# A change to a kernel

A Trainium2 kernel in raw Bass. Each change is traced through the code before it is run; then its result is given, and at the end why.

## The reference

~~~python
import numpy as np
import jax
import jax.numpy as jnp
def _softmax(x, axis=-1):
    return jax.nn.softmax(x, axis=axis)
def _gelu(x):
    return jax.nn.gelu(x, approximate=True)
def _silu(x):
    return jax.nn.silu(x)
def _sigmoid(x):
    return jax.nn.sigmoid(x)
def _layernorm(x, axis=-1, eps=1e-05):
    m = jnp.mean(x, axis=axis, keepdims=True)
    v = jnp.var(x, axis=axis, keepdims=True)
    return (x - m) / jnp.sqrt(v + eps)
def _scatter_add(tgt, idx, src, axis=0):
    return tgt.at[idx].add(src)
def _segment_sum(src, seg, n):
    return jax.ops.segment_sum(src, seg, n)
kernel_name = 'mk_adj_preln_d1_adj_r2_48ab88'
def setup_inputs(seed: int=0):
    np.random.seed(seed)
    _w = jnp.asarray
    def _rec_inputs():
        import jax
        import jax.numpy as jnp
        _gk = jax.random.key(seed)
        x = -0.0005207 + 1.001 * jax.random.normal(jax.random.fold_in(_gk, 1), (8192, 128), jnp.float32)
        _w = (1.0 + jnp.arange(8192, dtype=jnp.float32)) ** (-0.5)
        _w = _w / _w.mean()
        _pij = jnp.clip(0.00195312 * _w[:, None] * _w[None, :], 0.0, 1.0)
        _a = jax.random.uniform(jax.random.fold_in(_gk, 2), (8192, 8192)) < _pij
        adj = _a.astype(jnp.int32)
        return (x, adj)
    x, adj = _rec_inputs()
    def _L0_gnn_setup():
        import jax, jax.numpy as jnp
        import numpy as np
        ALPHA = 0.2
        NEG_INF = -9000000000000000.0
        key = jax.random.key(seed)
        k1, k2, k3, k4 = jax.random.split(key, 4)
        N, F_in, F_out = (4096, 128, 128)
        x = jax.random.normal(k1, (N, F_in), dtype=jnp.float32)
        adj = jax.random.randint(k2, (N, N), 0, 2, dtype=jnp.int32)
        W = jax.random.normal(k3, (F_in, F_out), dtype=jnp.float32) * (1.0 / np.sqrt(F_in))
        a = jax.random.normal(k4, (2 * F_out, 1), dtype=jnp.float32) * 0.05
        return {'x': x, 'adj': adj, 'W': W, 'a': a}
    _L0_gnn_all = _L0_gnn_setup()
    _L0_gnn_in = {k: v for k, v in _L0_gnn_all.items() if k in ('W', 'a')}
    del _L0_gnn_all
    return {'x': x, 'adj': adj, 'L0_gnn_W': _L0_gnn_in['W'], 'L0_gnn_a': _L0_gnn_in['a']}
def reference(x, adj, L0_gnn_W, L0_gnn_a):
    import jax
    import jax.numpy as jnp
    def _L0_gnn_ref(x, adj, W, a):
        import jax, jax.numpy as jnp
        import numpy as np
        ALPHA = 0.2
        NEG_INF = -9000000000000000.0
        h = x @ W
        F_out = h.shape[1]
        a1 = a[:F_out, 0]
        a2 = a[F_out:, 0]
        s1 = h @ a1
        s2 = h @ a2
        e = jax.nn.leaky_relu(s1[:, None] + s2[None, :], negative_slope=ALPHA)
        scores = jnp.where(adj > 0, e, NEG_INF)
        attention = jax.nn.softmax(scores, axis=1)
        h_prime = attention @ h
        return jax.nn.elu(h_prime)
    h = jnp.maximum(_layernorm(x, axis=-1), 0.0)
    x = x + _L0_gnn_ref(h, adj, L0_gnn_W, L0_gnn_a)
    return x
_drawn_inputs = setup_inputs
def setup_inputs(seed=0):
    import zlib
    import numpy as np
    out = dict(_drawn_inputs(seed))
    spreads = {}
    factors = {}
    for name, (base, spread) in spreads.items():
        noise = np.random.default_rng([zlib.crc32(name.encode()), seed]).standard_normal(out[name].shape)
        drawn = base * np.exp(spread * noise) if base else spread * noise
        out[name] = jnp.asarray(drawn.astype(out[name].dtype))
    for name, factor in factors.items():
        out[name] = (out[name] * factor).astype(out[name].dtype)
    return out
~~~

## The kernel

This version passes the check below. Parts that the changes do not touch are left out, as marked.

~~~python
import concourse.bass as bass
from concourse import mybir
from contextlib import ExitStack
dt = mybir.dt
ALU = mybir.AluOpType
ACT = mybir.ActivationFunctionType
AX = mybir.AxisListType
RMAX = bass.bass_isa.ReduceOp.max
ALPHA = 0.2
EPS = 1e-5
PLUS, MINUS = 0x20, 0x10
NOEDGE = PLUS | MINUS
# ... lines 13 to 15 left out
def build(nc, x, adj, W, a, out):
    N, F = x.shape
    P = 128
    NB = N // P
    NQ = 4
    QC = N // NQ
    NH = 2
    CC = QC // NH
    NS = 4
    NT = CC // 128
    NK = 4
    NJ = NH * NT * NK
    NI = NB // 2
    CH = 2 * NH
    R = F + 1
    CW = CC // 4
    G = NJ // NK
    XP = 4
    GP = G // XP
# ... lines 35 to 40 left out
    with ctx:
        def sb(name, shape, d):
            return ctx.enter_context(nc.sbuf_tensor(name, shape, d))
        def bank(name):
            return ctx.enter_context(nc.psum_tensor(name, [P, 512], f32))
        def sem(name):
            return ctx.enter_context(nc.semaphore(name))
# ... lines 48 to 50 left out
        minus = sb("minus", [P, NH, NS * CW], u32)
        plus = sb("plus", [P, NH, NS * CW], u32)
        uv = sb("uv", [P, NJ, 4 * R], f16)
        s2row = sb("s2row", [P, QC], f32)
        s1bias = sb("s1bias", [P, NB, NS], f32)
# ... lines 56 to 60 left out
        scaled_plus = sb("scaled_plus", [P, 2, 2 * R], f32)
        both = sb("both", [P, 2, 2 * R], f32)
        sums = sb("sums", [P, 2, R], f32)
        empty = sb("empty", [P, 2], f32)
        den = sb("den", [P, 2], f32)
        rden = sb("rden", [P, 2], f32)
        rscale = sb("rscale", [P, 2], f32)
        ident = sb("ident", [P, P], f32)
        ones = sb("ones", [P, P], f32)
        w_sb = sb("w_sb", [P, F], f32)
# ... lines 71 to 84 stand in the diff
        zmax = sb("zmax", [P, 3, NB], f32)
        hn = sb("hn", [P, 4, NQ, F], f32)
        slot_words = NS * CC
        raw_slot = [raw[:, q * slot_words:(q + 1) * slot_words].rearrange("p (s c) -> p s c", s=NS)
                    for q in range(CH)]
        uv_flat = uv[:, :, :].rearrange("p j c -> p (j c)")
        x_sb = uv_flat[:, 0:2 * NB * F].bitcast(f32).rearrange("p (m g f) -> p m g f", g=NQ, f=F)
        low_start = 3 * NJ // 4 * 4 * R
        hn_t_low = uv_flat[:, low_start:low_start + N].bitcast(f32).rearrange("p (m n) -> p m n", n=NK * P)
        hn_t = [hn_t_low[:, m, :] for m in range(G // 2)] + [hn_t_high[:, m, :] for m in range(G // 2)]
# ... lines 95 to 111 stand in the diff
        acc_minus = [bank(f"acc_minus{i}") for i in range(2)]
# ... lines 113 to 120 stand in the diff
        ident_ready = sem("ident_ready")
        ones_ready = sem("ones_ready")
        weights_step = sem("weights_step")
        pe_weights = sem("pe_weights")
        bound_root = sem("bound_root")
# ... lines 126 to 140 stand in the diff
        s2max_ready = sem("s2max_ready")
        bexp_ready = sem("bexp_ready")
        aexp_ready = sem("aexp_ready")
        mean_step = sem("mean_step")
        mean_mm = sem("mean_mm")
        rstd_ready = sem("rstd_ready")
        s2_part = sem("s2_part")
# ... lines 148 to 159 left out
        masks_ready = sem("masks_ready")
        chunk_summed = sem("chunk_summed")
# ... lines 162 to 182 left out
        def load_x(eng, i, quarters):
            for g in quarters:
                eng.dma_start(x_sb[:, GP * i:GP * (i + 1), g, :], x_quarters[g, :, GP * i:GP * (i + 1), :])\
                    .then_inc(x_landed[i], 16)
        def by_set(group):
# ... lines 188 to 193 stand in the diff
            return gr // 2 + 1
        def low_part(eng, gr, w):
            lo = uv[:, NK * gr:NK * gr + NK, 2 * R * w + R:2 * R * w + R + F]
            hi = uv[:, NK * gr:NK * gr + NK, 2 * R * w:2 * R * w + F]
            return eng.tensor_tensor(lo, uv32[:, gr % 2, w, :, :], hi, ALU.subtract)
        @block.sync
        def _(sp):
            sp.dma_start(w_sb[:, :], W).then_inc(w_landed, 16)
            for i in range(2):
                sp.dma_start(a_sb[:, i:i + 1], a[i * F:(i + 1) * F, :]).then_inc(w_landed, 16)
# ... lines 204 to 213 left out
            sp.wait_ge(low_pool, lows_pool(G - 1))
            sp.wait_ge(low_dve, lows_dve(G - 1))
# ... lines 216 to 223 left out
            sp.dma_start(out_tiles[:, NB - 4:NB - 2, :], result[:, :, :]).then_inc(result_stored, 16)
            sp.dma_start(xres[:, :, :], x_tiles[:, NB - 2:NB, :]).then_inc(xres_landed, 16)
            sp.wait_ge(result_ready, NI)
            sp.dma_start(out_tiles[:, NB - 2:NB, :], result[:, :, :]).then_inc(result_stored, 16)
            sp.wait_ge(result_stored, 16 * NI)
        @block.gpsimd
        def _(pool):
            pool.memset(ident[:, :], 0.0).then_inc(ident_ready, 1)
            pool.wait_ge(ident_ready, 1)
# ... lines 233 to 255 stand in the diff
                for w in range(1 + gr % 2):
                    pool.wait_ge(high_ready, 2 * gr + w + 1)
                    low_part(pool, gr, w).then_inc(low_pool, 1)
        @block.scalar
        def _(act):
            def edge_bytes(n, q, load=None, first=False):
                c = CH * n + q
                slot = q % 2
                if load is not None:
                    act.wait_ge(noedge_dve, c - 1)
                    act.wait_ge(noedge_act, c - 1)
                    load_adj(act, *load, (2, 3))
                act.wait_ge(adj_landed[q], 64 * n + 64)
                if not first:
                    act.wait_ge(code_turned, c - 1)
                act.activation(noedge[:, slot, S_DVE * CC:].bitcast(dt.int8),
                               raw_slot[q][:, S_DVE:, :].rearrange("p s c -> p (s c)"),
                               ACT.Sign, scale=2.0, bias=small[:, 7:8]).then_inc(noedge_act, 1)
            def signs(n, q, groups):
                h, slot = half(n, q), q % 2
                for s in groups:
                    act.activation(code[:, slot, s * CC:(s + 1) * CC], s2row[:, h * CC:(h + 1) * CC],
                                   ACT.Sign, bias=s1bias_at(n, q, s)).then_inc(signs_ready, 1)
# ... lines 279 to 284 left out
            def scale_plus(pair, par):
                first = isinstance(pair, int) and pair == 0
                act.wait_ge(chunk_summed, CH * pair + (3 + par if first else NH * par + NH))
                act.wait_ge(pair_factors, pair + 1)
                act.activation(scaled_plus[:, par, :], acc_plus[par][:, 0:2 * R], ACT.Copy,
                               scale=a_now[:, par:par + 1]).then_inc(plus_scaled, 1)
            def fetch_factors(pair):
                act.activation(a_now[:, :], a_plus[:, bass.ds(2 * pair, 2)], ACT.Copy)\
# ... lines 293 to 296 left out
            def root(i):
                part = slice(i * NB // XP, (i + 1) * NB // XP)
                act.wait_ge(var_ready, i + 1)
                act.activation(ln[:, 2, part], ln[:, 1, part], ACT.Sqrt).then_inc(root_ready, 1)
            def normalise(gr):
# ... lines 302 to 319 stand in the diff
                act.activation(s2row[:, 512 * i:512 * (i + 1)].rearrange("p (m b k) -> p m k b", k=NK, b=32),
# ... lines 321 to 362 stand in the diff
            signs(0, 2, (0,))
            high_parts(6)
            signs(0, 2, (1, 2, 3))
            high_parts(7)
            high_parts(8)
            edge_bytes(0, 3, load=(1, 1))
            signs(0, 3, (0,))
            high_parts(9)
            signs(0, 3, (1, 2))
            high_parts(10)
            signs(0, 3, (3,))
            act.wait_ge(s2_step, 6)
            act.activation(a_plus[:, :], zmax[:, 1, :], ACT.Exp).then_inc(aexp_ready, 1)
            act.activation(a_minus[:, :], zmax[:, 2, :], ACT.Exp).then_inc(aexp_ready, 1)
# ... lines 377 to 404 left out
            act.wait_ge(plus_scaled, NB - 2)
            fetch_factors(NI - 1)
            scale_plus(NI - 1, 0)
            scale_plus(NI - 1, 1)
            elu_exponential(NI - 1)
# ... lines 410 to 416 stand in the diff
                ins.then_inc(stats_step, 1)
                dve.wait_ge(stats_step, step[0])
            def variances(i):
                part = slice(i * NB // XP, (i + 1) * NB // XP)
                dve.wait_ge(x_landed[i], 16 * NQ)
                for b in range(i * NB // XP, (i + 1) * NB // XP):
                    ins = dve.bn_stats(stats[:, b, :], x_sb[:, b // NQ, b % NQ, :])
                after(ins)
                mean_e, m2_e = stats[:, part, 1], stats[:, part, 2]
                mean_o, m2_o = stats[:, part, 4], stats[:, part, 5]
                dve.tensor_tensor(ln[:, 3, part], mean_e, mean_o, ALU.add)
                dve.tensor_tensor(ln[:, 4, part], mean_e, mean_o, ALU.subtract)
                after(dve.tensor_tensor(ln[:, 5, part], m2_e, m2_o, ALU.add))
                dve.tensor_scalar(ln[:, 0, part], ln[:, 3, part], 0.5, None, ALU.mult)
                dve.tensor_scalar(ln[:, 5, part], ln[:, 5, part], 1.0 / F, EPS, ALU.mult, ALU.add)
                after(dve.tensor_tensor(ln[:, 6, part], ln[:, 4, part], ln[:, 4, part], ALU.mult))
                dve.scalar_tensor_tensor(ln[:, 1, part], ln[:, 6, part], 0.25, ln[:, 5, part],
                                         ALU.mult, ALU.add).then_inc(var_ready, 1)
            def inverse_roots(i):
                part = slice(i * NB // XP, (i + 1) * NB // XP)
                dve.wait_ge(root_ready, i + 1)
                after(dve.reciprocal(ln[:, 3, part], ln[:, 2, part]))
                after(dve.tensor_tensor(ln[:, 4, part], ln[:, 3, part], ln[:, 3, part], ALU.mult))
                after(dve.tensor_tensor(ln[:, 5, part], ln[:, 4, part], ln[:, 1, part], ALU.mult))
                after(dve.tensor_scalar(ln[:, 6, part], ln[:, 5, part], -0.5, 1.5, ALU.mult, ALU.add))
                after(dve.tensor_tensor(ln[:, 7, part], ln[:, 6, part], ln[:, 3, part], ALU.mult))
                dve.scalar_tensor_tensor(ln[:, 3, part], ln[:, 0, part], -1.0, ln[:, 7, part],
                                         ALU.mult, ALU.mult).then_inc(rstd_ready, 1)
            def evacuate(groups):
                for gr in groups:
                    dve.wait_ge(turned, gr + 1)
                    dve.tensor_scalar(by_set(hn_t[gr]), by_node(work[gr % 4]), 0.0, None, ALU.max, ALU.add,
                                      accum_out=colsum[:, gr:gr + 1]).then_inc(evac_dve, 1)
# ... lines 450 to 478 stand in the diff
                    dve.tensor_scalar(uv[:, sets, 2 * R * w + F], bexp[:, w, sets], FP16_TOP, None,
                                      ALU.mult).then_inc(den_ready, 1)
                dve.wait_ge(den_ready, 4 * h + 2)
                for w in range(2):
                    dve.scalar_tensor_tensor(uv[:, sets, 2 * R * w + R + F], bexp[:, w, sets], FP16_TOP,
# ... lines 484 to 497 stand in the diff
                dve.wait_ge(adj_landed[q], 64 * n + 64)
                if not first:
                    dve.wait_ge(code_ready, c - 1)
                dve.tensor_scalar(noedge[:, slot, 0:S_DVE * CC],
                                  raw_slot[q][:, 0:S_DVE, :].rearrange("p s c -> p (s c)"),
                                  0.0, float(NOEDGE), ALU.is_le, ALU.mult).then_inc(noedge_dve, 1)
            def codes(n, q):
                c = CH * n + q
                slot = q % 2
                dve.wait_ge(noedge_dve, c + 1)
                dve.wait_ge(noedge_act, c + 1)
                dve.wait_ge(signs_ready, NS * c + NS)
                dve.scalar_tensor_tensor(code_words[slot], code_words[slot], MINUS4, noedge_words[slot],
                                         ALU.bitwise_xor, ALU.bitwise_or).then_inc(code_ready, 1)
            def masks(n, q, first=False):
                c = CH * n + q
                slot = q % 2
                dve.wait_ge(code_ready, c + 1)
                if not first:
                    dve.wait_ge(chunk_summed, c - 1)
                dve.transpose(minus[:, slot, :].rearrange("p (t s a) -> p s t a", s=NS, a=32),
                              code_words[slot].rearrange("p (s t b) -> p s t b", s=NS, b=32))\
                    .then_inc(code_turned, 1)
                dve.wait_ge(code_turned, c + 1)
                dve.tensor_scalar(plus[:, slot, :], minus[:, slot, :], PLUS4, PLUS4,
                                  ALU.bitwise_and, ALU.bitwise_xor).then_inc(masks_ready, 1)
                dve.tensor_scalar(minus[:, slot, :], minus[:, slot, :], MINUS4, MINUS4,
                                  ALU.bitwise_and, ALU.bitwise_xor).then_inc(masks_ready, 1)
# ... lines 526 to 529 left out
            def add_minus(b, par):
                dve.wait_ge(plus_scaled, b + 1)
                dve.scalar_tensor_tensor(both[:, par, :], acc_minus[par][:, 0:2 * R], a_minus[:, bass.ds(b, 1)],
                                         scaled_plus[:, par, :], ALU.mult, ALU.add).then_inc(both_added, 1)
                dve.wait_ge(both_added, b + 1)
                dve.tensor_tensor(sums[:, par, :], both[:, par, 0:R], both[:, par, R:2 * R],
                                  ALU.add).then_inc(sums_ready, 1)
            def finish(pair):
                base = FINISH_STEPS * pair
                dve.wait_ge(sums_ready, 2 * pair + 2)
                dve.tensor_scalar(empty[:, :], sums[:, :, F], 0.0, None, ALU.is_equal).then_inc(finish_step, 1)
                dve.scalar_tensor_tensor(den[:, :], sums[:, :, F], 0.0, sums[:, :, F],
                                         ALU.is_equal, ALU.add).then_inc(finish_step, 1)
# ... lines 543 to 545 left out
                dve.tensor_scalar(rscale[:, :], rden[:, :], h_bound[:, :], None, ALU.mult).then_inc(finish_step, 1)
                dve.wait_ge(finish_step, base + 4)
                for par in range(2):
                    dve.tensor_scalar(fallback[:, par, :], mean_h[:, :], empty[:, par:par + 1], None,
                                      ALU.mult).then_inc(finish_step, 1)
                dve.wait_ge(finish_step, base + 6)
                for par in range(2):
                    ins = dve.scalar_tensor_tensor(y[:, par, :], sums[:, par, 0:F], rscale[:, par:par + 1],
                                                   fallback[:, par, :], ALU.mult, ALU.add)
                ins.then_inc(finish_step, 1)
                dve.wait_ge(finish_step, base + 7)
                dve.tensor_scalar(ymin[:, :, :], y[:, :, :], 0.0, None, ALU.min).then_inc(finish_step, 1)
            def finish_elu(pair):
                base = FINISH_STEPS * pair
                dve.wait_ge(elu_exp, pair + 1)
                dve.tensor_scalar(yexp[:, :, :], yexp[:, :, :], -1.0, None, ALU.add).then_inc(finish_step, 1)
                dve.wait_ge(finish_step, base + 9)
                dve.scalar_tensor_tensor(elu1[:, :, :], y[:, :, :], 0.0, yexp[:, :, :],
                                         ALU.max, ALU.add).then_inc(finish_step, 1)
                dve.wait_ge(finish_step, base + 10)
                dve.wait_ge(xres_landed, 16 * pair + 16)
            def put_result(pair, first=False):
                if not first:
                    dve.wait_ge(result_stored, 16 * pair)
# ... lines 570 to 622 stand in the diff
            dve.wait_ge(bscaled_ready, 2)
            def scaled_factors(gr):
                dve.wait_ge(h_mm, gr + 1)
# ... lines 626 to 629 left out
                h4 = work[gr % 4][:, :].rearrange("p (k f) -> p k f", k=NK)
                for w in range(2):
                    factor = bscaled[:, w, NK * gr:NK * gr + NK].rearrange("p (k o) -> p k o", o=1)\
                        .to_broadcast([P, NK, F])
                    dve.tensor_tensor(uv32[:, gr % 2, w, :, :], h4, factor, ALU.mult).then_inc(uv32_ready, 1)
            def low(gr):
                dve.wait_ge(high_ready, 2 * gr + 2)
# ... lines 637 to 658 stand in the diff
            scaled_factors(7)
            dve.wait_ge(h_mm, G // 2)
            denominators(1)
            codes(0, 2)
            scaled_factors(8)
            low(8)
            masks(0, 2)
            scaled_factors(9)
            edge_bytes(0, 3)
# ... lines 668 to 681 left out
            dve.tensor_scalar(a_minus[:, :], a_minus[:, :], MINUS_RESCALE, None, ALU.mult).then_inc(aexp_ready, 1)
# ... lines 683 to 698 left out
            iteration(1, first=True)
            with dve.Fori(2, NI) as n:
                iteration(n)
            add_minus(NB - 1, 1)
            finish(NI - 1)
            finish_elu(NI - 1)
            put_result(NI - 1)
        @block.tensor
        def _(pe):
# ... lines 708 to 735 stand in the diff
                for k in range(NK):
                    ins = pe.matmul(work[gr % 4][:, P * k:P * (k + 1)], hn_t[gr][:, P * k:P * (k + 1)],
# ... lines 738 to 762 stand in the diff
                     for i in range(2)]
            minus8 = [minus[:, i, :].bitcast(dt.float8e4).rearrange("p (t i k) -> p t k i", t=NT, k=NK)
                      for i in range(2)]
            def products(par, slot, gr):
                for k in range(NK):
                    j = NK * gr + k
                    ends = dict(start=(j == 0), stop=(j == NJ - 1))
                    pe.matmul(acc_plus[par][:, 0:2 * R], plus8[slot][:, gr % NT, k, :], uv[:, j, 0:2 * R], **ends)
                    ins = pe.matmul(acc_minus[par][:, 0:2 * R], minus8[slot][:, gr % NT, k, :],
                                    uv[:, j, 2 * R:4 * R], **ends)
                return ins
            def chunk(n, q):
                pe.wait_ge(masks_ready, 2 * CH * n + 2 * q + 2)
                pe.ldweights(uv[:, 0, 0:P], tile_position=(0, 0))
# ... lines 777 to 798 stand in the diff
                        pe.wait_ge(both_added, 2 * n + q // NH - 1)
                    chunk(n, q)
_INS = ['x', 'adj', 'L0_gnn_W', 'L0_gnn_a']
# ... lines 802 to 816 left out
~~~

## The check

Each version is built for the chip and then run in the instruction-level simulator with its race detector on. The run must end, and the outputs must be finite and agree with the reference within bounds. A version can fail by a data race, a semaphore race, a deadlock, NaN or inf, wrong values, a read of memory that it has not written, or a refusal by the build. The simulator fills memory that was never written with NaN and refuses most reads of bytes that still belong to an earlier tile.

## Change 1, to the kernel above

~~~diff
--- before.py
+++ after.py
@@ -71,14 +71,12 @@
         w_t = sb("w_t", [P, F], f32)
         w_sq = sb("w_sq", [P, F], f32)
         a_sb = sb("a_sb", [P, 2], f32)
-        wa2_rep = sb("wa2_rep", [P, 32], f32)
+        wa_rep = sb("wa_rep", [P, 2, 32], f32)
         colsum = sb("colsum", [P, G], f32)
         colmean = sb("colmean", [P, 1], f32)
         colmean_rep = sb("colmean_rep", [P, P], f32)
         s1col = sb("s1col", [P, NB], f32)
         small = sb("small", [P, 12], f32)
-        wa1_row = sb("wa1_row", [P, F], f32)
-        a1_rep = sb("a1_rep", [P, P], f32)
         hn_t_high = sb("hn_t_high", [P, G // 2, NK * P], f32)
         bexp = sb("bexp", [P, 2, NJ], f32)
         bscaled = sb("bscaled", [P, 2, NJ], f32)
@@ -95,17 +93,12 @@
         uv32 = hn[:, :, :, :].rearrange("p (i w) k f -> p i w k f", w=2)
         fallback, y, ymin, yexp, elu1, xres, result = [
             hn[:, i // 2, 2 * (i % 2):2 * (i % 2) + 2, :] for i in range(7)]
-        early = minus[:, :, :].rearrange("p i c -> p (i c)").bitcast(f32)
-        s1_terms = early[:, 0:NQ * F].rearrange("p (g f) -> p g f", f=F)
-        sel = early[:, NQ * F:2 * NQ * F].rearrange("p (s g a) -> p s g a", s=NS, g=NQ)
-        ln = early[:, 2 * NQ * F:2 * NQ * F + 8 * NB].rearrange("p (i b) -> p i b", b=NB)
-        stats = early[:, 2 * NQ * F + 8 * NB:2 * NQ * F + 14 * NB].rearrange("p (b i) -> p b i", i=6)
-        between = uv_flat[:, low_start - 2 * N // 4:low_start].bitcast(f32)
-        s1_half = between[:, 0:NQ * 64].rearrange("p (g f) -> p g f", f=64)
-        s1_product = between[:, NQ * 64:NQ * 64 + F]
-        s1_folded = between[:, N // 8:N // 4].rearrange("p (m g f) -> p m g f", g=NQ, f=32)
-        s2_turned = plus[:, :, :].rearrange("p h c -> p (h c)").bitcast(f32)\
-            .rearrange("p (j a) -> p j a", a=32)
+        early = uv_flat[:, low_start - N // 2:low_start].bitcast(f32)
+        sel = early[:, 0:NQ * P].rearrange("p (g q a) -> p g q a", g=NQ, q=NQ)
+        ln = early[:, NQ * P:NQ * P + 8 * NB].rearrange("p (i b) -> p i b", b=NB)
+        stats = early[:, NQ * P + 8 * NB:NQ * P + 14 * NB].rearrange("p (b i) -> p b i", i=6)
+        s1_turned = early[:, NQ * P + 14 * NB:NQ * P + 22 * NB].rearrange("p (t a) -> p t a", a=32)
+        s2_turned = uv_flat[:, 0:2 * NJ * 32].bitcast(f32).rearrange("p (j a) -> p j a", a=32)
         noedge_words = [noedge[:, h, :].bitcast(u32) for h in range(NH)]
         code_words = [code[:, h, :].bitcast(u32) for h in range(NH)]
         acc_plus = [bank(f"acc_plus{i}") for i in range(2)]
@@ -113,8 +106,9 @@
         work = [bank(f"work{i}") for i in range(4)]
         s2_ps = acc_plus
         s1b_ps = acc_minus[0][:, 0:NS * NB]
-        mean_ps = acc_minus[0][:, NS * NB:NS * NB + F]
+        s1_ps = acc_minus[1]
         misc_ps = acc_minus[1]
+        mean_ps = acc_minus[1][:, 0:F]
         x_landed = [sem(f"x_landed{i}") for i in range(XP)]
         w_landed = sem("w_landed")
         adj_landed = [sem(f"adj_landed{q}") for q in range(CH)]
@@ -126,15 +120,18 @@
         stats_step = sem("stats_step")
         var_ready = sem("var_ready")
         root_ready = sem("root_ready")
-        hn_ready = sem("hn_ready")
+        hn_act = sem("hn_act")
+        centred = sem("centred")
+        hn_pool = sem("hn_pool")
         turned = sem("turned")
         evac_dve = sem("evac_dve")
         evac_act = sem("evac_act")
-        s1_step = sem("s1_step")
-        s1_product_done = sem("s1_product_done")
-        s1_summed = sem("s1_summed")
-        s1b_mm = sem("s1b_mm")
+        s1_mm = sem("s1_mm")
+        s1_transposed = sem("s1_transposed")
+        s1_spread_mm = sem("s1_spread_mm")
         s1bias_ready = sem("s1bias_ready")
+        s1col_ready = sem("s1col_ready")
+        minus_one = sem("minus_one")
         s2_mm = sem("s2_mm")
         s2_copied = sem("s2_copied")
         s2_step = sem("s2_step")
@@ -188,6 +185,8 @@
             return group.rearrange("f (k g b) -> f k g b", k=NK, g=NQ)
         def by_node(bank_):
             return bank_[:, :].rearrange("f (g b k) -> f k g b", g=NQ, k=NK)
+        def by_quarter(row, i):
+            return row.rearrange("p (g t) -> p g t", g=NQ)[:, :, NK * XP * i:NK * XP * (i + 1)]
         def lows_pool(gr):
             return gr + 1 + (gr + 1) // 2
         def lows_dve(gr):
@@ -233,23 +232,22 @@
             pool.affine_select(out=ident[:, :], in_=ident[:, :], compare_op=ALU.not_equal, fill=1.0,
                                base=0, pattern=[[-1, P]], channel_multiplier=1).then_inc(ident_ready, 1)
             pool.wait_ge(ident_ready, 2)
-            for s in range(NS):
-                for g in range(NQ):
-                    pool.tensor_copy(sel[:, s, g, :], ident[:, 32 * s:32 * s + 32]).then_inc(ident_ready, 1)
-            pool.wait_ge(weights_step, 6)
-            row = wa1_row[:, :].rearrange("p (o f) -> p o f", o=1).to_broadcast([P, NQ, F])
-            for i in range(G // 2):
-                gr = 2 * i + 1
-                pool.wait_ge(hn_ready, gr + 1)
+            for g in range(NQ):
+                for q in range(NQ):
+                    pool.tensor_copy(sel[:, g, q, :], ident[:, 32 * g:32 * g + 32]).then_inc(ident_ready, 1)
+            for i in range(XP):
+                gr = GP * i + GP - 1
+                part = slice(NQ * gr, NQ * gr + NQ)
+                def along(row):
+                    return ln[:, row, part].rearrange("p (g o) -> p g o", o=1).to_broadcast([P, NQ, F])
+                pool.wait_ge(rstd_ready, i + 1)
                 if i:
-                    pool.wait_ge(s1_step, 3 * i)
-                pool.tensor_tensor(s1_terms[:, :, :], hn[:, gr % 4, :, :], row, ALU.mult).then_inc(s1_step, 1)
-                pool.wait_ge(s1_step, 3 * i + 1)
-                pool.tensor_tensor(s1_half[:, :, :], s1_terms[:, :, 0:64], s1_terms[:, :, 64:128], ALU.add)\
-                    .then_inc(s1_step, 1)
-                pool.wait_ge(s1_step, 3 * i + 2)
-                pool.tensor_tensor(s1_folded[:, i, :, :], s1_half[:, :, 0:32], s1_half[:, :, 32:64], ALU.add)\
-                    .then_inc(s1_step, 1)
+                    pool.wait_ge(turned, gr - 3)
+                pool.tensor_tensor(hn[:, gr % 4, :, :], x_sb[:, gr, :, :], along(0), ALU.subtract)\
+                    .then_inc(centred, 1)
+                pool.wait_ge(centred, i + 1)
+                pool.tensor_tensor(hn[:, gr % 4, :, :], hn[:, gr % 4, :, :], along(7), ALU.mult)\
+                    .then_inc(hn_pool, 1)
             pool.wait_ge(s2_step, 1)
             pool.partition_all_reduce(small[:, 1:2], small[:, 0:1], P, RMAX).then_inc(s2max_ready, 1)
             for gr in range(G):
@@ -302,18 +300,14 @@
                 act.wait_ge(rstd_ready, gr // GP + 1)
                 if gr >= 4:
                     act.wait_ge(turned, gr - 3)
-                    if gr % 2:
-                        act.wait_ge(s1_step, 3 * (gr // 2 - 2) + 1)
-                    else:
-                        act.wait_ge(s1_product_done, 2 * gr - 4)
                 for g in range(NQ):
                     b = NQ * gr + g
-                    ins = act.activation(hn[:, gr % 4, g, :], x_sb[:, gr, g, :], ACT.Relu,
+                    ins = act.activation(hn[:, gr % 4, g, :], x_sb[:, gr, g, :], ACT.Identity,
                                          scale=ln[:, 7, b:b + 1], bias=ln[:, 3, b:b + 1])
-                ins.then_inc(hn_ready, 1)
+                ins.then_inc(hn_act, 1)
             def evacuate(gr):
                 act.wait_ge(turned, gr + 1)
-                act.activation(by_set(hn_t[gr]), by_node(work[gr % 4]), ACT.Copy,
+                act.activation(by_set(hn_t[gr]), by_node(work[gr % 4]), ACT.Relu,
                                accum_out=colsum[:, gr:gr + 1]).then_inc(evac_act, 1)
             def s2_rows(i):
                 act.wait_ge(s2_mm, i + 1)
@@ -321,42 +315,43 @@
                                s2_ps[i % 2][:, :].rearrange("p (m k b) -> p m k b", k=NK, b=32),
                                ACT.Copy).then_inc(s2_copied, 1)
             root(0)
-            act.wait_ge(weights_step, 5)
-            act.activation(small[:, 3:4], small[:, 2:3], ACT.Sqrt, scale=float(F)).then_inc(bound_root, 1)
             for gr in range(G):
-                normalise(gr)
-                if gr % GP == GP - 2 and gr // GP + 1 < XP:
-                    root(gr // GP + 1)
+                if gr % GP == GP - 1:
+                    if gr // GP + 1 < XP:
+                        root(gr // GP + 1)
+                else:
+                    normalise(gr)
+                if gr == 3:
+                    act.wait_ge(weights_step, 4)
+                    act.activation(small[:, 3:4], small[:, 2:3], ACT.Sqrt, scale=float(F)).then_inc(bound_root, 1)
                 if gr >= 2 and gr % 2:
                     evacuate(gr - 2)
                 if gr in (9, 13):
                     s2_rows(gr // 4 - 2)
+            act.wait_ge(minus_one, 1)
+            edge_bytes(0, 0, first=True)
             evacuate(G - 1)
             s2_rows(2)
+            act.wait_ge(s1bias_ready, 1)
+            signs(0, 0, (0, 1))
             s2_rows(3)
+            signs(0, 0, (2, 3))
             def high_parts(gr):
                 for w in range(2):
                     act.wait_ge(uv32_ready, 2 * gr + w + 1)
                     act.activation(uv[:, NK * gr:NK * gr + NK, 2 * R * w:2 * R * w + F],
                                    uv32[:, gr % 2, w, :, :], ACT.Copy).then_inc(high_ready, 1)
-            act.wait_ge(s1bias_ready, 1)
-            edge_bytes(0, 0, first=True)
-            act.wait_ge(s2_copied, 4)
-            act.wait_ge(s1bias_ready, 2)
-            signs(0, 0, (0, 1))
             act.wait_ge(s2_step, 3)
             act.activation(bexp[:, 0, :], s2_turned[:, :, 0], ACT.Exp, bias=small[:, 4:5]).then_inc(bexp_ready, 1)
             act.activation(bexp[:, 1, :], s2_turned[:, :, 0], ACT.Exp, bias=small[:, 5:6],
                            scale=ALPHA).then_inc(bexp_ready, 1)
             high_parts(0)
-            signs(0, 0, (2, 3))
+            edge_bytes(0, 1, first=True)
             high_parts(1)
-            edge_bytes(0, 1, first=True)
-            signs(0, 1, (0,))
+            signs(0, 1, (0, 1))
             high_parts(2)
-            signs(0, 1, (1, 2))
+            signs(0, 1, (2, 3))
             high_parts(3)
-            signs(0, 1, (3,))
             high_parts(4)
             high_parts(5)
             edge_bytes(0, 2, load=(1, 0))
@@ -410,7 +405,7 @@
         @block.vector
         def _(dve):
             dve.memset(ones[:, :], 1.0).then_inc(ones_ready, 1)
-            dve.memset(small[:, 7:8], -1.0).then_inc(s1bias_ready, 1)
+            dve.memset(small[:, 7:8], -1.0).then_inc(minus_one, 1)
             step = [0]
             def after(ins):
                 step[0] += 1
@@ -450,29 +445,40 @@
             def weights():
                 dve.wait_ge(w_landed, 48)
                 dve.tensor_tensor(w_sq[:, :], w_sb[:, :], w_sb[:, :], ALU.mult).then_inc(weights_step, 1)
-                dve.wait_ge(ones_ready, 1)
-                dve.tensor_scalar(a1_rep[:, :], ones[:, :], a_sb[:, 0:1], None, ALU.mult).then_inc(weights_step, 1)
                 dve.wait_ge(pe_weights, 1)
                 dve.tensor_copy(w_t[:, :], misc_ps[:, 0:F]).then_inc(weights_step, 1)
-                dve.wait_ge(pe_weights, 4)
-                dve.tensor_scalar(wa2_rep[:, :], ones[:, 0:32], misc_ps[:, 128:129], None, ALU.mult)\
-                    .then_inc(weights_step, 1)
+            def weights_end():
+                dve.wait_ge(ones_ready, 1)
+                dve.wait_ge(pe_weights, 3)
+                for i in range(2):
+                    ins = dve.tensor_scalar(wa_rep[:, i, :], ones[:, 0:32], misc_ps[:, 128 + i:129 + i], None,
+                                            ALU.mult)
+                ins.then_inc(weights_step, 1)
                 dve.reduce_max(small[:, 2:3], misc_ps[:, 256:256 + F], AX.X).then_inc(weights_step, 1)
-                dve.tensor_copy(wa1_row[:, :], misc_ps[:, 384:384 + F]).then_inc(weights_step, 1)
             def bound():
                 dve.wait_ge(bound_root, 1)
                 dve.tensor_scalar(h_bound[:, :], small[:, 3:4], 1e-30, None, ALU.max).then_inc(weights_step, 1)
-                dve.wait_ge(weights_step, 7)
+                dve.wait_ge(weights_step, 5)
                 dve.reciprocal(small[:, 6:7], h_bound[:, :]).then_inc(weights_step, 1)
-            def s1_of(gr):
-                dve.wait_ge(hn_ready, gr + 1)
-                for g in range(NQ):
-                    if gr or g:
-                        dve.wait_ge(s1_product_done, 2 * gr + g)
-                    b = G * g + gr
-                    dve.tensor_tensor_reduce(out=s1_product, in0=hn[:, gr % 4, g, :], in1=wa1_row[:, :],
-                                             scale=1.0, scalar=0.0, op0=ALU.mult, op1=ALU.add,
-                                             accum_out=s1col[:, b:b + 1]).then_inc(s1_product_done, 1)
+            def s1_turn(i):
+                dve.wait_ge(s1_mm, i + 1)
+                if i:
+                    dve.wait_ge(s1_spread_mm, i)
+                dve.transpose(s1_turned[:, :, :], s1_ps[:, :].rearrange("p (t a) -> p t a", a=32))\
+                    .then_inc(s1_transposed, 1)
+            def s1_copy(i):
+                dve.wait_ge(s1_spread_mm, i + 1)
+                dve.tensor_copy(by_quarter(s1bias[:, :, :].rearrange("p b s -> p (b s)"), i),
+                                by_quarter(s1b_ps, i)).then_inc(s1bias_ready, 1)
+            def s2_piece(i):
+                dve.wait_ge(s2_copied, i + 1)
+                if i == 0:
+                    dve.wait_ge(hn_act, GP - 1)
+                    dve.wait_ge(hn_pool, 1)
+                part = s2row[:, 512 * i:512 * (i + 1)]
+                dve.reduce_max(small[:, 8 + i:9 + i], part, AX.X).then_inc(s2_part, 1)
+                dve.transpose(s2_turned[:, 16 * i:16 * (i + 1), :].rearrange("p (t k) a -> p t k a", k=NK),
+                              part.rearrange("p (t b k) -> p t k b", b=32, k=NK)).then_inc(s2_part, 1)
             def denominators(h):
                 sets = slice(NJ // NH * h, NJ // NH * (h + 1))
                 for w in range(2):
@@ -484,14 +490,18 @@
                                              uv[:, sets, 2 * R * w + F], ALU.mult, ALU.subtract)\
                         .then_inc(den_ready, 1)
             def constants():
+                dve.wait_ge(s1bias_ready, XP)
+                for s in range(NS):
+                    rows = slice(32 * s, 32 * s + 32)
+                    ins = dve.tensor_copy(s1col[rows, :], s1bias[rows, :, s])
+                ins.then_inc(s1col_ready, 1)
+                dve.wait_ge(s1col_ready, 1)
+                dve.tensor_scalar(zmax[:, 0, :], s1col[:, :], small[:, 1:2], None, ALU.add).then_inc(s2_step, 1)
+                dve.wait_ge(s2_step, 4)
                 dve.tensor_scalar(zmax[:, 1, :], zmax[:, 0, :], 1.0 - ALPHA, 0.0, ALU.mult, ALU.min)\
                     .then_inc(s2_step, 1)
                 dve.tensor_scalar(zmax[:, 2, :], zmax[:, 0, :], ALPHA - 1.0, 0.0, ALU.mult, ALU.min)\
                     .then_inc(s2_step, 1)
-                dve.reduce_sum(colmean[:, :], colsum[:, :], AX.X).then_inc(mean_step, 1)
-                dve.wait_ge(mean_step, 1)
-                dve.tensor_scalar(colmean_rep[:, :], ones[:, :], colmean[:, :], 1.0 / N,
-                                  ALU.mult, ALU.mult).then_inc(mean_step, 1)
             def edge_bytes(n, q, first=False):
                 c = CH * n + q
                 slot = q % 2
@@ -570,53 +580,50 @@
                 dve.tensor_tensor(result[:, :, :], elu1[:, :, :], xres[:, :, :], ALU.add)\
                     .then_inc(result_ready, 1)
             variances(0)
+            inverse_roots(0)
             weights()
-            inverse_roots(0)
             variances(1)
-            s1_of(0)
+            weights_end()
+            inverse_roots(1)
             evacuate((0,))
             bound()
-            inverse_roots(1)
-            s1_of(2)
+            variances(2)
             evacuate((2,))
-            variances(2)
-            s1_of(4)
+            inverse_roots(2)
             evacuate((4,))
-            inverse_roots(2)
-            s1_of(6)
+            variances(3)
             evacuate((6,))
-            variances(3)
-            s1_of(8)
+            inverse_roots(3)
+            s1_turn(0)
             evacuate((8,))
-            inverse_roots(3)
-            s1_of(10)
+            s1_copy(0)
+            edge_bytes(0, 0, first=True)
             evacuate((10,))
-            s1_of(12)
+            s1_turn(1)
+            s2_piece(0)
             evacuate((12,))
-            s1_of(14)
+            s1_copy(1)
+            s2_piece(1)
             evacuate((14,))
-            dve.wait_ge(s1_step, 3 * G // 2)
-            odd = s1col[:, :].rearrange("p (g m o) -> p m g o", g=NQ, o=2)[:, :, :, 1]
-            dve.reduce_sum(odd, s1_folded, AX.X).then_inc(s1_summed, 1)
-            for i in range(4):
-                dve.wait_ge(s2_copied, i + 1)
-                part = s2row[:, 512 * i:512 * (i + 1)]
-                dve.reduce_max(small[:, 8 + i:9 + i], part, AX.X).then_inc(s2_part, 1)
-                dve.transpose(s2_turned[:, 16 * i:16 * (i + 1), :].rearrange("p (t k) a -> p t k a", k=NK),
-                              part.rearrange("p (t b k) -> p t k b", b=32, k=NK)).then_inc(s2_part, 1)
+            s1_turn(2)
+            dve.wait_ge(evac_act, G // 2)
+            dve.wait_ge(evac_dve, G // 2)
+            dve.reduce_sum(colmean[:, :], colsum[:, :], AX.X).then_inc(mean_step, 1)
+            s1_copy(2)
+            s2_piece(2)
+            s1_turn(3)
+            s2_piece(3)
             dve.wait_ge(s2_part, 8)
             dve.reduce_max(small[:, 0:1], small[:, 8:12], AX.X).then_inc(s2_step, 1)
-            dve.wait_ge(s1b_mm, 1)
-            dve.tensor_copy(s1bias[:, :, :].rearrange("p b s -> p s b"),
-                            s1b_ps.rearrange("p (s b) -> p s b", s=NS)).then_inc(s1bias_ready, 1)
+            s1_copy(3)
+            dve.tensor_scalar(colmean_rep[:, :], ones[:, :], colmean[:, :], 1.0 / N,
+                              ALU.mult, ALU.mult).then_inc(mean_step, 1)
             dve.wait_ge(s2max_ready, 1)
             dve.tensor_scalar(small[:, 4:5], small[:, 1:2], -1.0, None, ALU.mult).then_inc(s2_step, 1)
             dve.tensor_scalar(small[:, 5:6], small[:, 1:2], -ALPHA, None, ALU.mult).then_inc(s2_step, 1)
-            dve.wait_ge(s1_summed, 1)
-            dve.tensor_scalar(zmax[:, 0, :], s1col[:, :], small[:, 1:2], None, ALU.add).then_inc(s2_step, 1)
-            edge_bytes(0, 0, first=True)
+            codes(0, 0)
             dve.wait_ge(bexp_ready, 2)
-            dve.wait_ge(weights_step, 8)
+            dve.wait_ge(weights_step, 6)
             for w in range(2):
                 dve.tensor_scalar(bscaled[:, w, :], bexp[:, w, :], small[:, 6:7], FP16_TOP,
                                   ALU.mult, ALU.mult).then_inc(bscaled_ready, 1)
@@ -637,22 +644,21 @@
                 low_part(dve, gr, 1).then_inc(low_dve, 1)
             scaled_factors(0)
             denominators(0)
-            constants()
             low(0)
+            masks(0, 0, first=True)
             scaled_factors(1)
-            codes(0, 0)
-            masks(0, 0, first=True)
             scaled_factors(2)
             edge_bytes(0, 1, first=True)
             low(2)
             scaled_factors(3)
-            codes(0, 1)
-            masks(0, 1, first=True)
             dve.wait_ge(mean_mm, 1)
             dve.tensor_copy(mean_h[:, :], mean_ps).then_inc(mean_step, 1)
+            codes(0, 1)
             scaled_factors(4)
+            masks(0, 1, first=True)
             scaled_factors(5)
             low(4)
+            constants()
             scaled_factors(6)
             edge_bytes(0, 2)
             low(6)
@@ -708,28 +714,41 @@
             pe.wait_ge(w_landed, 48)
             pe.wait_ge(ident_ready, 2)
             pe.transpose(misc_ps[:, 0:F], w_sb[:, :], ident[:, :]).then_inc(pe_weights, 1)
-            pe.wait_ge(weights_step, 3)
+            pe.wait_ge(weights_step, 2)
             pe.matmul(misc_ps[:, 256:256 + F], ones[:, :], w_sq[:, :], start=True, stop=True)\
                 .then_inc(pe_weights, 1)
-            pe.matmul(misc_ps[:, 128:129], w_t[:, :], a_sb[:, 1:2], start=True, stop=True).then_inc(pe_weights, 1)
-            pe.matmul(misc_ps[:, 384:384 + F], a1_rep[:, :], w_t[:, :], start=True, stop=True)\
-                .then_inc(pe_weights, 1)
+            pe.matmul(misc_ps[:, 128:130], w_t[:, :], a_sb[:, :], start=True, stop=True).then_inc(pe_weights, 1)
             def evacuated(upto):
                 if upto >= 1:
                     pe.wait_ge(evac_dve, (upto + 1) // 2)
                 if upto >= 2:
                     pe.wait_ge(evac_act, upto // 2)
-            def s2_along(i):
+            def scores_along(i):
                 evacuated(4 * i + 4)
                 if i >= 2:
                     pe.wait_ge(s2_copied, i - 1)
                 part = hn_t_low if i < 2 else hn_t_high[:, :, :]
                 view = part.rearrange("f m (k g b) -> f g (m k) b", k=NK, g=NQ)
-                first = 4 * NK * (i % 2)
+                first = GP * NK * (i % 2)
                 for g in range(NQ):
-                    ins = pe.matmul(s2_ps[i % 2][32 * g:32 * g + 32, :], wa2_rep[:, :],
-                                    view[:, g, first:first + 4 * NK, :], start=True, stop=True)
+                    ins = pe.matmul(s2_ps[i % 2][32 * g:32 * g + 32, :], wa_rep[:, 1, :],
+                                    view[:, g, first:first + GP * NK, :], start=True, stop=True)
                 ins.then_inc(s2_mm, 1)
+                if i:
+                    pe.wait_ge(s1_transposed, i)
+                view = part.rearrange("f m (k g b) -> f g m b k", k=NK, g=NQ)
+                first = GP * (i % 2)
+                for g in range(NQ):
+                    ins = pe.matmul(s1_ps[32 * g:32 * g + 32, :], wa_rep[:, 0, :],
+                                    view[:, g, first:first + GP, :, :], start=True, stop=True)
+                ins.then_inc(s1_mm, 1)
+            def s1_spread(i):
+                pe.wait_ge(s1_transposed, i + 1)
+                pe.wait_ge(ident_ready, 2 + NQ * NQ)
+                for g in range(NQ):
+                    ins = pe.matmul(by_quarter(s1b_ps, i)[:, g, :], sel[:, g, :, :].rearrange("p q a -> p (q a)"),
+                                    s1_turned[:, :, 0], start=True, stop=True)
+                ins.then_inc(s1_spread_mm, 1)
             def h_group(gr):
                 if gr >= 4:
                     pe.wait_ge(uv32_ready, 2 * gr - 6)
@@ -738,25 +757,24 @@
                                     w_sb[:, :], start=True, stop=True)
                 ins.then_inc(h_mm, 1)
             for gr in range(G):
-                pe.wait_ge(hn_ready, gr + 1)
+                if gr % GP == GP - 1:
+                    pe.wait_ge(hn_pool, gr // GP + 1)
+                else:
+                    pe.wait_ge(hn_act, gr + 1 - gr // GP)
                 evacuated(gr - 3)
                 for k in range(NQ):
                     ins = pe.transpose(work[gr % 4][:, P * k:P * (k + 1)], hn[:, gr % 4, k, :], ident[:, :])
                 ins.then_inc(turned, 1)
-                if gr == 2:
+                if gr == GP + 2:
                     pe.wait_ge(weights_step, 4)
                 if gr % GP == 2 and gr >= GP:
-                    s2_along(gr // GP - 1)
-            s2_along(3)
-            pe.wait_ge(s1_summed, 1)
-            pe.wait_ge(s1_product_done, NQ * G // 2)
-            pe.wait_ge(ident_ready, 2 + NS * NQ)
-            for s in range(NS):
-                ins = pe.matmul(s1b_ps[:, NB * s:NB * (s + 1)], sel[:, s, :, :].rearrange("p g b -> p (g b)"),
-                                s1col[:, :], start=True, stop=True)
-            ins.then_inc(s1b_mm, 1)
+                    scores_along(gr // GP - 1)
+                if gr % GP == 3 and gr >= GP:
+                    s1_spread(gr // GP - 1)
+            scores_along(XP - 1)
             for gr in range(4):
                 h_group(gr)
+            s1_spread(XP - 1)
             pe.wait_ge(mean_step, 2)
             pe.matmul(mean_ps, colmean_rep[:, :], w_sb[:, :], start=True, stop=True).then_inc(mean_mm, 1)
             plus8 = [plus[:, i, :].bitcast(dt.float8e4).rearrange("p (t i k) -> p t k i", t=NT, k=NK)
@@ -777,22 +795,31 @@
                 for t in range(NT):
                     ins = products(q // NH, q % 2, NT * (q % NH) + t)
                 ins.then_inc(chunk_summed, 1)
-            pe.wait_ge(s2_copied, 4)
-            pe.wait_ge(s1bias_ready, 2)
-            pe.wait_ge(mean_step, 3)
-            for gr in range(G):
+            pe.wait_ge(s2_copied, XP)
+            pe.wait_ge(s1bias_ready, XP)
+            def first_products(par, gr):
                 pe.wait_ge(low_pool, lows_pool(gr))
                 pe.wait_ge(low_dve, lows_dve(gr))
                 if gr % NT == 0:
                     pe.wait_ge(den_ready, 4 * (gr // NT) + 4)
-                for par in range(2):
-                    if gr % NT == 0:
-                        pe.wait_ge(masks_ready, 4 * (gr // NT) + 2 * par + 2)
-                    ins = products(par, par, gr)
-                    if gr % NT == NT - 1:
-                        ins.then_inc(chunk_summed, 1)
-                if gr + 4 < G:
-                    h_group(gr + 4)
+                    pe.wait_ge(masks_ready, 4 * (gr // NT) + 2 * par + 2)
+                ins = products(par, par, gr)
+                if gr % NT == NT - 1:
+                    ins.then_inc(chunk_summed, 1)
+            for first in range(0, G, NT):
+                for gr in range(first, first + 4):
+                    first_products(0, gr)
+                    if gr + 4 < G:
+                        h_group(gr + 4)
+                if first == 0:
+                    pe.wait_ge(mean_step, 3)
+                for gr in range(first + 4, first + 8):
+                    first_products(0, gr)
+                    first_products(1, gr - 4)
+                    if gr + 4 < G:
+                        h_group(gr + 4)
+                for gr in range(first + 4, first + 8):
+                    first_products(1, gr)
             with pe.Fori(1, NI) as n:
                 for q in range(CH):
                     if q % NH == 0:
~~~

### Trace

1. Hunks in order.
- Buffers: `wa2_rep` becomes `wa_rep` [P,2,32]. `wa1_row` and `a1_rep` go.
- Views: `early` moves from `minus` into `uv_flat`, holding `sel`, `ln`, `stats` and `s1_turned`. `s2_turned` moves to `uv_flat[0:4096]`.
- Banks: `s1_ps` and `mean_ps` are in `acc_minus[1]`, `s1b_ps` in `acc_minus[0]`.
- Semaphores: `hn_ready` splits into `hn_act`, `centred` and `hn_pool`; the s1 semaphores other than `s1bias_ready` are new.
- Pool: it normalises groups 3, 7, 11, 15.
- ACT: `Identity` normalise, `Relu` evacuation, new tail order; `act.wait_ge(s2_copied, 4)` goes.
- DVE: `s1_turn`, `s1_copy`, `s2_piece`, `weights_end`, a new `constants` and a new order.
- PE: `scores_along`, `s1_spread`, `first_products`.

2. Do the views overlap? `low_start` = 48·516 = 24768, so `early` is f16 20672..24768, or 2048 f32. `sel` is 0..512, `ln` 512..1024, `stats` 1024..1408, `s1_turned` 1408..1920. `x_sb` ends at 16384 and `hn_t_low` spans 24768..32960. These are disjoint. `s2_turned` covers `x_sb` groups 0 to 3; `s2_piece(0)` waits `hn_act` 3 (groups 0, 1, 2) and `hn_pool` 1 (group 3). Closed.

3. When does uv reclaim `early`? It is sets 40 to 47. `denominators(1)` follows `dve.wait_ge(h_mm, G // 2)`, and DVE has already waited `s1_spread_mm` 4 in `s1_copy(3)`, so `sel` and `s1_turned` are dead. `high_parts(0)` follows the `bexp` reads of `s2_turned`. Closed.

4. Is the s1 arithmetic right? `s1_ps` row 32g, column 128m+4b+k, holds a node in tile order. The 32×32 transpose puts node 32s+c of group m at partition 32g+c, t = 4m+s. `sel[:, g]` copies partitions 32g+a to every 32q+a. The result lands at column 64g+16i+4m+s, which is (b s) with b = 16g+gr. `constants` takes `s1bias[rows, :, s]`, giving node 32s+a. Values agree. The [128,4,32,4] moving operand has 512 columns, one bank.

5. Normalisation: Pool computes (x − `ln[0]`)·`ln[7]`; ACT uses scale `ln[7]` and bias `ln[3]` = −mean·rstd. Relu moves to the evacuations, where DVE already takes max with 0. The PE count `gr + 1 - gr // GP` at gr=8 is 7: groups 0, 1, 2, 4, 5, 6, 8. At gr=14 it is 12. Pool waits `turned` gr−3 before reusing slot 3. Closed.

6. `weights_step`: `w_sq` 1, `w_t` 2, `wa_rep` 3, `reduce_max` 4, `h_bound` 5, reciprocal 6. ACT waits 4, `bound` 5, `bscaled` 6, PE 2 and then 4 at gr=6, before `wa_rep` is read and bank `acc_minus[1]` rewritten. Agrees.

7. Bank collisions. `s1_spread(i+1)` writes `acc_minus[0]` after `s1_transposed` i+2; `s1_copy(i)` precedes `s1_turn(i+1)` on DVE for every i. Scores i rewrite `acc_minus[1]` after `s1_transposed` i. The mean matmul waits `mean_step` 2, issued after `s1_turn(3)`. `first_products(1, 0)` comes after `mean_step` 3. No collision.

8. Deadlock in the front end? The tightest place is PE gr=7: `s1_spread(0)` needs `s1_turn(0)`, which is behind `inverse_roots(3)`, needing ACT `root(3)` at gr=11. ACT first needs `turned` 8 for `evacuate(7)` and 7 for normalise 10; both are reached before `s1_spread(0)`. DVE then waits `evac_act` 8; ACT's `evacuate(15)` needs `turned` 16 and the loaded adjacency, neither behind DVE's position. No cycle.

9. First products: at gr=4 PE needs `low(4)`; DVE before it needs `h_mm` up to 6, and PE has done 8. `mean_step` 3 needs `scaled_factors(3)`, with `h_mm` 4. `first_products(1, 0)` needs `masks_ready` 4, before `low(4)`. `chunk_summed` counts par 0, par 1, par 0, par 1, matching 3+par. Closed on the printed lines.

10. `colmean_rep` reads `colmean` without the old `mean_step` 1 wait. Between them DVE waits `s2_part` 8, whose last increment comes from a DVE transpose issued later than the `reduce_sum`. The Trainium skill calls the VectorE queue strict FIFO. The later completion covers it.

11. Does anything replace ACT's `s2_copied` wait? `signs(0, 0, (0, 1))` reads `s2row[:, h * CC:(h + 1) * CC]`. The body of `half` is left out, but chunk 0 feeds product groups 0 to 7, so the read is columns 0..1023. They are written by ACT's `s2_rows(0)` and `s2_rows(1)`. `signs` itself has no wait.

12. ACT waits after `s2_rows(1)`, in order: `rstd_ready` 4, `turned` 11, `turned` 14, `minus_one`, `adj_landed[0]`, `turned` 16, `s2_mm` 3, `s1bias_ready` 1. Which follows `s2_copied` 2? PE waits only `s2_copied` 1 in `scores_along(2)`, so `turned` 16 and `s2_mm` 3 cover `s2_rows(0)` alone. `s2_copied` 2 is awaited by DVE's `s2_piece(1)` and PE's `scores_along(3)`. `s2_piece(1)` comes after `s1_copy(0)`, and after the `s1_turn(1)` and evacuations that PE needed by gr=15. `s1bias_ready` 1 is `s1_copy(0)`. None covers columns 512..1023.

13. Does ACT's own order suffice? The Trainium skill's Vector engine page says a same-engine read after write is unsafe without a semaphore, and reports a stale ScalarE accumulator as the next op's scale. Its measured hazard vanishes with one intervening DVE op, and here several ACT instructions intervene, so stale data is unlikely. A detector asks for an ordering edge, though. This code takes such edges on one engine: Pool on `ident_ready`, DVE on `code_turned`, formerly ACT on `s2_copied`.

14. Remaining signs: `signs(0, 0, (2, 3))` follows `s2_rows(3)`, whose `s2_mm` 4 comes after PE's `s2_copied` 2. `signs(0, 1, ...)` follows `s2_step` 3, after all pieces and `s1_copy(3)`. The `s1bias` columns for blocks 0 and 1 come from `s1_copy(0)`; later copies write from column 16 up. Only the first two signs are exposed.

15. Weighing: layout, arithmetic, counts and banks hold, and no cycle appears. The one fault is the unordered ACT write of `s2row[512:1024]` by `s2_rows(1)` against the read in `signs(0, 0, (0, 1))`. It is missing on every schedule; whether the detector counts in-order ACT execution with instructions between as ordering is uncertain. The forecast is a data race there, with a pass as the alternative.

Verdict before the run: it fails with a data race (chance of passing: 39 in 100).

### Result

The version passed the check.

## Why change 1 passed

A near version failed with a data race:

~~~text
RaceCondition: Single-core race (core 0)
READ(colsum) without proper synchronization with prior op WRITE(colsum) which is DVE instruction #138, but this READ is only synchronized with DVE instructions through #135.
Prior Instruction I-990 : DVE TensorScalarPtr wait:S[turned]>=13 out=[dt.float32@hn_t_high_set+2048:[[4096, 128], [1, 512]], dt.float32@colsum_set+12:[[16, 128], [1, 1]]] in=[dt.float32@work0_set:[[512, 128], [1, 4], [4, 128]], 0] op0=AluOpType.max reverse0=False op1=AluOpType.add reverse1=False apply_transpose=False is_tensor_scalar_addr=False is_scalar_tensor_tensor=False is_tensor_tensor_scan=False negate_second_output=False  update:S[evac_dve]++1
[cut]
~~~

From that version to this one:

~~~diff
--- before.py
+++ after.py
@@ -608,4 +608,5 @@
             s1_turn(2)
             dve.wait_ge(evac_act, G // 2)
+            dve.wait_ge(evac_dve, G // 2)
             dve.reduce_sum(colmean[:, :], colsum[:, :], AX.X).then_inc(mean_step, 1)
             s1_copy(2)
~~~

The easiest place to break is `dve.reduce_sum(colmean[:, :], colsum[:, :], AX.X)`, now placed before `s2_piece(2)`. It reads all 16 columns of `colsum`, and DVE and ACT evacuations write 8 each. `dve.wait_ge(evac_act, G // 2)` covers the ACT half, and `dve.wait_ge(evac_dve, G // 2)` covers DVE's own writes.

The near version lacked only that second wait. Its message names the evacuation of group 12 (`turned` at least 13, `colsum` offset 12) as DVE #138, while the read is ordered only through #135. Counting back, #135 is likely `s1_turn(1)`: PE's `scores_along(2)` waits `s1_transposed` 2, and `s1_turn(2)` waits the resulting `s1_mm` 3. The evacuations of groups 12 and 14 come later.

The rule, from the message, is that a DVE read needs a semaphore chain reaching the earlier DVE write, or an explicit drain between them; issue order is not enough. The Trainium skill also says a same-engine read after write is not made safe by the DRAIN, though one intervening op removed its measured hazard, so the checker asks for more here.

Before the change, `reduce_sum` followed waits on `s2_copied` 4, and `s2_along(3)` had called `evacuated(16)`, which covered all the evacuations.

On a chip. No chip run of this version is shown, and a pass in the simulator leaves that open.

The trace in hindsight. Step 12 went wrong, and steps 13 to 15 rest on it. It listed `turned` 16 and `s2_mm` 3 and concluded that they "cover `s2_rows(0)` alone", following only `s2_copied` and the evacuation counts. PE's wait before transposing group 14 was missed: `pe.wait_ge(hn_act, gr + 1 - gr // GP)` needs 12, which `normalise(14)` supplies. ACT issues `normalise(14)` after `s2_rows(1)` at gr=13. PE then issues `scores_along(2)`, so ACT's `s2_mm` 3 wait in `s2_rows(2)` already covers ACT through `normalise(14)`, and therefore `s2_rows(1)`. The message's "synchronized with DVE instructions through #135" shows that ordering is counted in this way. The first two signs were never exposed.

Step 8 mentioned DVE's wait for `evac_act` 8 only as a deadlock risk. No step checked the moved `colsum` read or its `evac_dve` wait, the riskiest spot.

To carry over. When a change drops or moves a wait between a write and a read on one engine, follow each remaining wait back through every count its producer waited for. A wait met only by a later compute instruction of that in-order engine also covers the earlier compute write.
